# A change to a kernel

A Trainium2 kernel in raw Bass. Each change is traced through the code before it is run; then its result is given, and at the end why.

## The inputs

From the reference program:

~~~python
kernel_name = 'mk_perceiver_d1_seqx_r4_2d76fa'
~~~

The reference program's inputs, by name, type and shape:

~~~text
x: float32 [64, 32, 256]
ctx_1024: float32 [64, 257, 256]
L0_xattn_w_q: float32 [256, 1024]
L0_xattn_w_k: float32 [256, 1024]
L0_xattn_w_v: float32 [256, 1024]
L0_xattn_w_o: float32 [1024, 256]
L0_attn_Wq: float32 [256, 256]
L0_attn_Wk: float32 [256, 256]
L0_attn_Wv: float32 [256, 256]
L0_attn_Wo: float32 [256, 256]
L0_attn_bo: float32 [256]
L0_ffn_w_gate: float32 [704, 256]
L0_ffn_w_up: float32 [704, 256]
L0_ffn_w_down: float32 [256, 704]
~~~

## The kernel

This version passes the check below. Parts that the changes do not touch are left out, as marked.

~~~python
from contextlib import ExitStack
import concourse.bass as bass
from concourse import mybir
P = 128
ALU = mybir.AluOpType
ACT = mybir.ActivationFunctionType
F32 = mybir.dt.float32
U32 = mybir.dt.uint32
BF16 = mybir.dt.bfloat16
AX_X = mybir.AxisListType.X
LN_EPS = 1e-5
MASK_ADD = -10000.0
# ... lines 13 to 20 left out
class Chain:
    def __init__(self, eng, sem, per_tile):
        self.eng, self.sem, self.per_tile = eng, sem, per_tile
    def begin(self, tile):
        self.base, self.n = tile * self.per_tile, 0
    def __call__(self, ins):
        self.n += 1
        assert self.n <= self.per_tile
        ins.then_inc(self.sem, 1)
        self.eng.wait_ge(self.sem, self.base + self.n)
    def later(self, ins):
        self.n += 1
        ins.then_inc(self.sem, 1)
    def sync(self):
        self.eng.wait_ge(self.sem, self.base + self.n)
    def end(self):
        assert self.n == self.per_tile, (self.n, self.per_tile)
def perceiver_layer(nc, x, ctx_1024, xw_q, xw_k, xw_v, xw_o, sw_q, sw_k, sw_v, sw_o, sb_o,
                    w_gate, w_up, w_down, out):
    B, SQ, D = x.shape
    SK = ctx_1024.shape[1]
    XI = xw_q.shape[1]
    F = w_gate.shape[0]
    H = 16
    XD, SD = XI // H, D // H
    N = B * SQ
    T = N // P
    BT = P // SQ
    KD = D // P
    XP = XI // P
    FC = -(-F // P)
    FR = F - (FC - 1) * P
    NB, FB = D // QBLK, F // QBLK
    HG = P // SQ
# ... lines 55 to 70 stand in the diff
        ident = sb("ident", [P, P])
        xwq = sb("xwq", [P, KD, XI])
        xwk = sb("xwk", [P, KD, XI])
        xwv = sb("xwv", [P, KD, XI])
        xwo = sb("xwo", [P, XP, D])
        swq, swk, swv, swo = (sb(n, [P, KD, D]) for n in ("swq", "swk", "swv", "swo"))
        bo_rows = sb("bo_rows", [P, D])
        wgT = sb("wgT", [P, KD, F])
        wuT = sb("wuT", [P, KD, F])
        wdT = sb("wdT", [P, FC, D])
        neg_half = sb("neg_half", [P, T])
        key_mask = sb("key_mask", [P, SK])
# ... lines 83 to 88 stand in the diff
        NS = T - 1 - W0
        WB = -(-NBLK // NS)
        WS = WB * QBLK
        w_raw = sb("w_raw", [P, NS * WS])
        w_cur, w_pow, w_xn = sb("w_cur", [P, WS]), sb("w_pow", [P, WS]), sb("w_xn", [P, WS])
        w_amax, w_scale, w_inv = sb("w_amax", [P, WB]), sb("w_scale", [P, WB]), sb("w_inv", [P, WB])
        s_dw, s_wq = sem("weight_steps"), sem("weight_slice_quantised")
        needs_all_keys = sb("needs_all_keys", [P, 1], mybir.dt.int32)
# ... lines 97 to 99 left out
        a_v = sb("a_v", [P, H, SD + 1])
# ... lines 101 to 108 left out
        SLAB = BT * SK * D // P
        wt_bank = (bank[2], bank[3], bank45[:, 0, :], bank45[:, 1, :], bank67[:, 1, :])
# ... lines 111 to 117 left out
        for c0 in range(0, FC, 2):
            for rows, cs in ((P, [c for c in (c0, c0 + 1) if F - c * P >= P]),
                             (FR, [c for c in (c0, c0 + 1) if F - c * P < P])):
                if cs:
                    groups.append(([(w_down_at + k * F + c * P, rows, P, (i * KD + k) * P)
                                    for i, c in enumerate(cs) for k in range(KD)], rows, len(cs) * D,
                                   wdT[0:rows, cs[0]:cs[-1] + 1, :].rearrange("p c d -> p (c d)")))
        def statistics(part, step):
# ... lines 126 to 129 left out
            nc.vector.tensor_scalar(n_ve[:, t0:t1], n_mv[:, t0:t1, 1], LN_EPS, None, ALU.add).then_inc(s_n_ve, 1)
# ... lines 131 to 151 left out
        def cross_attention():
            with ExitStack() as st1:
                def psb(name, shape, dt=F32):
                    return st1.enter_context(nc.sbuf_tensor("x_" + name, shape, dt))
                NAT = 3
                c_first = psb("keys_in_rows", [P, NAT, D])
                crows = psb("first_keys", [P, KD, T - NAT, BT, SQ])
                call = psb("first_keysT", [P, KD, T - NAT, BT, SQ])
# ... lines 160 to 164 left out
                kb = psb("k_blocks", [P, XP, BT, 2, SQ])
                v = psb("v", [P, XI])
                pr = psb("probs", [P, H, SQ])
                pm, psum_, pinv = psb("pmax", [P, H]), psb("psum", [P, H]), psb("pinv", [P, H])
                pT = psb("probsT", [P, H, SQ])
                oT = psb("oT", [P, XP, BT, SQ])
# ... lines 171 to 182 left out
                s_const, s_const_ready = sem("const_steps"), sem("const_ready")
# ... lines 184 to 196 left out
                s_s, s_sh, s_e, s_p = sem("scores"), sem("shifted"), sem("exp_ready"), sem("probsT_ready")
# ... lines 198 to 206 left out
                ctx_heads = ctx_1024.rearrange("(t f) s d -> f s t d", f=BT)
                ctx_blocks = ctx_1024.rearrange("(t f) s d -> s t f d", f=BT)
                KB = KD * P // 32
                ctx_slabs = ctx_1024.rearrange("b s d -> (b s d)").rearrange("(t p n) -> p t n", t=T, p=P)
                def sp_program(sp):
# ... lines 212 to 214 left out
                    def load_key_rows(part):
                        t0, t1 = NPARTS[part]
                        for f in range(BT):
# ... lines 218 to 262 left out
                def pool_program(pool):
                    def masks():
# ... lines 265 to 267 left out
                        for g in range(HG):
                            rows = slice(g * SQ, (g + 1) * SQ)
                            step(nc.gpsimd.affine_select(out=key_mask[rows, :], in_=key_mask[rows, :],
# ... lines 271 to 275 left out
                    def blanks():
                        if w_down_at + KD * F < w_raw.shape[1]:
                            nc.gpsimd.memset(w_raw[:, w_down_at + KD * F:], 0.0)
                        step(nc.gpsimd.memset(head_rows[:], 1.0))
# ... lines 280 to 285 left out
                        nc.gpsimd.memset(a_v[:], 1.0).then_inc(s_clear, 1)
                        nc.gpsimd.memset(f_hqT[:], 0.0).then_inc(s_clear, 1)
                        nc.gpsimd.memset(key_copies[:], 0.0)
                        step(nc.gpsimd.memset(causal_rows[:], 0.0))
                        step(nc.gpsimd.affine_select(out=causal_rows[0:SQ], in_=causal_rows[0:SQ],
                                                     compare_op=ALU.is_ge, fill=NEG_HUGE, base=0,
                                                     pattern=[[0, BT], [1, SQ]], channel_multiplier=-1))
                        step(nc.gpsimd.affine_select(out=key_copies[:], in_=key_copies[:],
                                                     compare_op=ALU.not_equal, fill=1.0, base=0,
                                                     pattern=[[0, H], [1, SQ]], channel_multiplier=-1))
                        step(nc.gpsimd.affine_select(out=head_rows[:], in_=head_rows[:], compare_op=ALU.is_ge,
# ... lines 297 to 303 stand in the diff
                                            base=0, pattern=[[-1, P]], channel_multiplier=1)
                    step(nc.gpsimd.memset(neg_half[:], -0.5))
                    for part, (t0, t1) in enumerate(PARTS):
                        pool.wait_ge(s_ve, part + 1)
                        nc.gpsimd.tensor_tensor(rstd[:, t0:t1], ve[:, t0:t1], neg_half[:, t0:t1],
                                                ALU.pow).then_inc(s_rstd, 1)
                        if part == 0:
                            masks()
                            blanks()
# ... lines 313 to 315 left out
                def pe_program(pe):
                    def turn(t):
# ... lines 318 to 321 left out
                        if isinstance(t, int) and t < NAT:
                            pe.wait_ge(s_c0[0 if t == 0 else 1], 16 * BT)
# ... lines 324 to 327 left out
                    def project_q(t):
                        if not (isinstance(t, int) and t == 0):
                            pe.wait_ge(s_x1, t)
                        for j in range(XP):
                            for k in range(KD):
                                last = nc.tensor.matmul(bank67[:, j // 4, (j % 4) * P:(j % 4 + 1) * P],
# ... lines 334 to 344 left out
                    def scores(t):
# ... lines 346 to 348 left out
                        for j in range(XP):
                            for b in range(BT):
                                last = nc.tensor.matmul(bank[0][b * SQ:(b + 1) * SQ, j * 2 * SQ:(j + 1) * 2 * SQ],
                                                        qT[:, j, b * SQ:(b + 1) * SQ],
                                                        kb[:, j, b].rearrange("p h k -> p (h k)"),
                                                        start=True, stop=True, tile_position=(0, b * SQ))
                        last.then_inc(s_s, 1)
                    def project_v(t, last_o):
                        if last_o is not None:
                            pe.wait_ge(s_oc, last_o)
                        for half in range(2):
                            for k in range(KD):
                                last = nc.tensor.matmul(bank45[:, half, :], xcT[:, KD + k, :],
# ... lines 362 to 364 left out
                    def weigh(t, spread):
                        pe.wait_ge(s_p, t + 1)
                        pe.wait_ge(s_vc, t + 1)
                        if spread is not None:
                            pe.wait_ge(s_kc, spread + 1)
                            pe.wait_ge(s_kca, spread + 1)
                        for h in range(H):
                            j, half = h // 2, (h % 2) * XD
                            for b in range(BT):
                                rows = slice(b * SQ, (b + 1) * SQ)
                                last = nc.tensor.matmul(bank2345[half:half + XD, b, j * SQ:(j + 1) * SQ],
                                                        v[rows, h * XD:(h + 1) * XD], pT[rows, h, :],
                                                        start=True, stop=True, tile_position=(b * SQ, half))
                        last.then_inc(s_o, 1)
                    def output(t):
                        pe.wait_ge(s_oc, t + 1)
                        for j in range(XP):
                            last = nc.tensor.matmul(bank67[:, 0, 0:D], oT[:, j].rearrange("p b q -> p (b q)"),
# ... lines 383 to 425 left out
                    for n, (parts, rows, width, dst) in enumerate(groups):
# ... lines 427 to 438 left out
                def act_program(act):
# ... lines 440 to 447 left out
                    def copy_q(t):
                        act.wait_ge(s_q, t + 1)
                        act.wait_ge(s_qu, t + 1)
                        nc.scalar.copy(qT[:].rearrange("p (a j) n -> p a (j n)", a=2), bank67[:]).then_inc(s_qc, 1)
# ... lines 452 to 454 left out
                    def copy_v(t):
                        act.wait_ge(s_v, t + 1)
                        nc.scalar.copy(v[:].rearrange("p (a n) -> p a n", a=2), bank45[:]).then_inc(s_vc, 1)
                    def copy_o(t):
                        act.wait_ge(s_o, t + 1)
                        nc.scalar.copy(oT[:].rearrange("p j b q -> p b j q"),
                                       bank2345[:, :, 0:XP * SQ].rearrange("p b (j q) -> p b j q", q=SQ))\
# ... lines 462 to 467 left out
                    def spread_k(t):
                        act.wait_ge(s_k, t + 1)
                        for i in range(2):
                            rows = slice(i * XD, (i + 1) * XD)
                            last = nc.scalar.copy(kb[rows, 4:8, :, i, :].rearrange("p j b k -> p (j b) k"),
                                                  bank[3][rows, :].rearrange("p (n k) -> p n k", k=SQ))
# ... lines 474 to 487 left out
                    for part, (t0, t1) in enumerate(KPARTS):
# ... lines 489 to 503 left out
                    for n, (parts, rows, width, dst) in enumerate(groups):
                        act.wait_ge(s_wt, n + 1)
                        nc.scalar.copy(dst, wt_bank[n % len(wt_bank)][0:rows, 0:width]).then_inc(s_wtc, 1)
                def dve_program(dve):
# ... lines 508 to 512 left out
                    def spread_k(t):
                        dve.wait_ge(s_k, t + 1)
                        for i in range(2):
                            rows = slice(i * XD, (i + 1) * XD)
                            last = nc.vector.tensor_copy(kb[rows, 0:4, :, i, :].rearrange("p j b k -> p (j b) k"),
                                                         bank[2][rows, :].rearrange("p (n k) -> p n k", k=SQ))
                        last.then_inc(s_kc, 1)
                    def softmax_shift(t):
                        dve.wait_ge(s_s, t + 1)
                        step(nc.vector.scalar_tensor_tensor(
                            out=pr[:], in0=bank[0][:].rearrange("p (h k) -> p h k", h=H), scalar=XD ** -0.5,
                            in1=key_mask[:, 0:SQ].unsqueeze(1).to_broadcast([P, H, SQ]),
                            op0=ALU.mult, op1=ALU.add))
                        step(nc.vector.tensor_reduce(pm[:], pr[:], AX_X, ALU.max))
                        nc.vector.tensor_tensor(pr[:], pr[:], pm[:].unsqueeze(2).to_broadcast([P, H, SQ]),
                                                ALU.subtract).then_inc(s_sh, 1)
                    def watch_queries(t):
                        dve.wait_ge(s_qc, t + 1)
                        nc.vector.tensor_reduce(q_red[:], qT[:], AX_X, ALU.max,
# ... lines 532 to 534 left out
                    def watch_context(t):
                        dve.wait_ge(s_sl, 16 * t + 16)
                        slab_step.begin(t)
                        nc.vector.tensor_reduce(c_red[:], slab[:], AX_X, ALU.max,
# ... lines 539 to 542 left out
                    def softmax_divide(t):
                        dve.wait_ge(s_e, t + 1)
                        step(nc.vector.tensor_reduce(psum_[:], pr[:], AX_X, ALU.add))
                        step(nc.vector.reciprocal(pinv[:], psum_[:]))
                        step(nc.vector.tensor_tensor(pr[:], pr[:], pinv[:].unsqueeze(2).to_broadcast([P, H, SQ]),
# ... lines 548 to 550 left out
                    def add_residual(t):
                        dve.wait_ge(s_y, t + 1)
                        nc.vector.tensor_tensor(tile_of(xall, t), bank67[:, 0, 0:D], tile_of(xall, t),
                                                ALU.add).then_inc(s_x1, 1)
# ... lines 555 to 565 left out
                    def row_statistics(part):
# ... lines 567 to 574 left out
                        start(nc.vector.tensor_scalar(ve[:, t0:t1], mv[:, t0:t1, 1], LN_EPS, None, ALU.add))
                        dve.sem_inc(s_ve, 1)
                    def tile_step(t, residual, context, rows, spread, slice_):
# ... lines 578 to 586 left out
                        if rows:
# ... lines 588 to 596 left out
                    start = Chain(dve, s_ln, 3 * len(PARTS))
                    step = Chain(dve, s_d, 2 + 1 + 3)
                    slab_step = Chain(dve, s_dc, 1)
                    w_step = Chain(dve, s_dw, 9)
# ... lines 601 to 612 left out
                    nc.vector.tensor_tensor(wk_abs[:, 0, :], wk_abs[:, 0, :], wk_abs[:, 1, :], ALU.add)\
# ... lines 614 to 643 left out
                    fin = Chain(dve, s_fin, 5)
# ... lines 645 to 649 left out
                    n_step = Chain(dve, s_n, 2)
# ... lines 651 to 655 left out
                    fin(nc.vector.tensor_reduce(tops[0:XP, 1:2], bank[0][0:XP, 0:2], AX_X, ALU.max))
# ... lines 657 to 662 left out
                    fin(nc.vector.tensor_reduce(tops_all[:], bank[1][0:1, 0:2 * P].rearrange("p (i n) -> p i n", n=P),
                                                AX_X, ALU.max))
# ... lines 665 to 673 left out
        def all_keys():
            with ExitStack() as st1:
                def psb(name, shape, dt=F32):
                    return st1.enter_context(nc.sbuf_tensor("g_" + name, shape, dt))
# ... lines 678 to 694 left out
                qz = psb("q_padded", [P, H, SQ])
# ... lines 696 to 698 left out
                neg_max = psb("neg_max", [P, H // HG])
                esum = psb("exp_sum", [P, H // HG])
                einv = psb("exp_inv", [P, H // HG])
# ... lines 702 to 724 left out
                G = H // HG
# ... lines 726 to 728 left out
                keys = bank45
# ... lines 730 to 754 left out
                def pe_program(pe):
                    with failed(pe):
# ... lines 757 to 766 left out
                        with pe.Fori(0, B) as b:
# ... lines 768 to 783 left out
                            for n in range(NKV):
                                if n >= 2:
                                    pe.wait_ge(s_kvc, b * NKV + n)
                                for k in range(KD):
                                    if n < XP:
                                        last = nc.tensor.matmul(bank45[:, n % 2, 0:SK], xwk[:, k, n * P:(n + 1) * P],
                                                                ctxT[:, k, :], start=(k == 0), stop=(k == KD - 1))
                                    else:
                                        c, half = divmod(n - XP, 2)
                                        m = crows(c)
                                        last = nc.tensor.matmul(bank45[0:m, n % 2, 0:VH],
# ... lines 795 to 800 left out
                            def scores(g):
                                for r in range(HG):
                                    h = g * HG + r
                                    last = nc.tensor.matmul(bank[1 + g % 2][r * SQ:(r + 1) * SQ, 0:SK], qz[:, h, :],
                                                            kT[:, h // 2, :], start=True, stop=True,
                                                            tile_position=(0, r * SQ))
                                last.then_inc(s_s, 1)
                            scores(0)
                            for g in range(G):
# ... lines 810 to 818 left out
                                for r in range(HG):
                                    h = g * HG + r
                                    half = (h % 2) * XD
                                    for c in range(KC):
                                        m = crows(c)
                                        last = nc.tensor.matmul(
                                            bank67[half:half + XD, 0, (h // 2) * SQ:(h // 2 + 1) * SQ],
                                            v[0:m, c, h * XD:(h + 1) * XD], pT[0:m, g % 2, c, r * SQ:(r + 1) * SQ],
                                            start=(c == 0), stop=(c == KC - 1), tile_position=(0, half))
# ... lines 828 to 830 left out
                            for j in range(XP):
                                last = nc.tensor.matmul(bank67[0:SQ, 1, 0:D], oT[:, j, :], xwo[:, j, :],
                                                        start=(j == 0), stop=(j == XP - 1))
                            last.then_inc(s_y, 1)
                def act_program(act):
                    with failed(act):
# ... lines 837 to 843 left out
                        with act.Fori(0, B) as b:
                            act.wait_ge(s_ct, b + 2)
                            nc.scalar.copy(ctxT[:], keys[:, :, 0:SK]).then_inc(s_cc, 1)
                            for n in range(NKV):
                                act.wait_ge(s_kv, b * NKV + n + 1)
                                if n < XP:
                                    nc.scalar.copy(kT[:, n, :], bank45[:, n % 2, 0:SK]).then_inc(s_kvc, 1)
                                else:
                                    c, half = divmod(n - XP, 2)
                                    m = crows(c)
                                    nc.scalar.copy(v[0:m, c, half * VH:(half + 1) * VH],
                                                   bank45[0:m, n % 2, 0:VH]).then_inc(s_kvc, 1)
                            for g in range(G):
                                act.wait_ge(s_m, b * G + g + 1)
                                nc.scalar.activation(sc[:, g % 2, :], sc[:, g % 2, :], ACT.Exp,
                                                     bias=neg_max[:, g:g + 1], scale=1.0,
# ... lines 860 to 866 left out
                            nc.scalar.copy(oT[:], bank67[:, 0, 0:XP * SQ].rearrange("p (j q) -> p j q", j=XP))\
# ... lines 868 to 870 left out
                            nc.scalar.copy(y[:], bank67[0:SQ, 1, 0:D]).then_inc(s_yc, 1)
                        act.wait_ge(s_n_shift, 3)
                def dve_program(dve):
                    with failed(dve):
                        dve.wait_ge(s_xl, 16)
                        step = Chain(dve, s_ln, T)
# ... lines 877 to 883 left out
                        nc.vector.tensor_scalar(ve[:], mv[:, :, 1], LN_EPS, None, ALU.add).then_inc(s_ve, 1)
# ... lines 885 to 893 left out
                        step = Chain(dve, s_gd, 3 * G)
                        with dve.Fori(0, B) as b:
                            step.begin(b)
                            dve.wait_ge(s_q, b + 1)
                            for half in range(2):
                                rows = slice(half * XD, (half + 1) * XD)
                                nc.vector.tensor_copy(
                                    qz[rows, :, :].rearrange("p (j o) q -> p o j q", o=2)[:, half],
                                    bank[0][rows, 0:XP * SQ].rearrange("p (j q) -> p j q", j=XP)).then_inc(s_qc, 1)
                            for g in range(G):
                                dve.wait_ge(s_s, b * G + g + 1)
                                step(nc.vector.scalar_tensor_tensor(out=sc[:, g % 2, :], in0=bank[1 + g % 2][:, 0:SK],
                                                                    scalar=XD ** -0.5, in1=key_mask[:],
                                                                    op0=ALU.mult, op1=ALU.add))
                                nc.vector.tensor_reduce(neg_max[:, g:g + 1], sc[:, g % 2, :], AX_X, ALU.max,
# ... lines 909 to 916 left out
                        nc.vector.tensor_tensor(xall[:].rearrange("p t d -> p (t d)"),
                                                xall[:].rearrange("p t d -> p (t d)"),
                                                xnT[:].rearrange("p k n -> p (k n)"), ALU.add).then_inc(s_x1, 1)
# ... lines 920 to 924 left out
                        n_step = Chain(dve, s_n, 1)
                        n_step.begin(2)
                        statistics(2, n_step)
                        shifts(dve, 2)
                return sp_program, pool_program, pe_program, act_program, dve_program
        def rest():
            with ExitStack() as st2:
                def psb(name, shape, dt=F32):
                    return st2.enter_context(nc.sbuf_tensor(name, shape, dt))
# ... lines 934 to 940 stand in the diff
                a_inv = psb("a_inv", [P, H])
                a_o = psb("a_o", [P, D])
                a_oT = psb("a_oT", [P, KD, P])
                a_res = psb("a_res", [P, D])
                f_stats, f_mv, f_ve, f_rstd = psb("f_stats", [P, 6]), psb("f_mv", [P, 2]), psb("f_ve", [P, 1]), \
                    psb("f_rstd", [P, 1])
                f_xn = psb("f_xn", [P, D])
                f_grid_x = psb("f_grid_x", [P, D])
# ... lines 949 to 958 left out
                s_a = sem("a_dve_steps")
                s_fx, s_f = sem("x_dve_steps"), sem("f_dve_steps")
                s_n_xn = sem("n_xn_ready")
                s_n_xt, s_n_xc = sem("n_xn_turned"), sem("n_xnT_ready")
                s_a_qk, s_a_qc, s_a_kb = sem("a_qk_projected"), sem("a_qT_ready"), sem("a_kblocks_ready")
                s_a_v, s_a_vc = sem("a_v_projected"), sem("a_v_ready")
                s_a_s, s_a_sh, s_a_e = sem("a_scores"), sem("a_shifted"), sem("a_exp_ready")
# ... lines 966 to 975 left out
                s_f_g, s_f_u, s_f_th, s_f_h = sem("f_gate"), sem("f_up"), sem("f_tanh_ready"), sem("f_hidden_ready")
                s_f_hq, s_f_ht, s_f_hc = sem("f_hq_ready"), sem("f_hq_turned"), sem("f_hqT_ready")
                s_f_d, s_f_out, s_stored = sem("f_down"), sem("f_out_ready"), sem("out_stored")
                A_STEPS, X_STEPS, F_STEPS = 2, 1 + 2 + 1 + 3 + 2, 2 + 3 + 2
                def steps(eng, step):
                    for t in range(-1, 3):
                        step(t, True, t >= 0, t >= 1, t >= 2, False)
                    with eng.Fori(3, T - 1) as t:
# ... lines 984 to 989 stand in the diff
                    sp.sem_inc(s_stored, 16)
                    with sp.Fori(0, T) as t:
                        sp.wait_ge(s_f_out, t + 2)
                        sp.dma_start(out_dram[:, bass.ds(t, 1), :].rearrange("p o d -> p (o d)"),
                                     f_out[:]).then_inc(s_stored, 16)
                    sp.wait_ge(s_stored, 16 * T + 16)
                def pool_program(pool):
                    def root(ve, rstd, ready, done, t):
                        pool.wait_ge(ready, t + 1)
                        nc.gpsimd.tensor_tensor(rstd[:], ve[:], neg_half[:, 0:1], ALU.pow).then_inc(done, 1)
                    def rescale_x(t):
# ... lines 1001 to 1003 left out
                        nc.gpsimd.tensor_tensor(f_xq[:].rearrange("p (n e) -> p n e", e=QBLK),
                                                f_xn[:].rearrange("p (n e) -> p n e", e=QBLK),
                                                f_scale_x[:].unsqueeze(2).to_broadcast([P, NB, QBLK]),
                                                ALU.mult).then_inc(s_f_xq, 1)
                    def residual(t):
                        pool.wait_ge(s_x2, t + 1)
                        nc.gpsimd.tensor_tensor(a_res[:], xall[:, bass.ds(t, 1), :].rearrange("p o d -> p (o d)"),
                                                bo_rows[:], ALU.add).then_inc(s_a_res, 1)
                    def step(t, project, attend, norm, gate, down):
                        if norm:
                            root(f_ve, f_rstd, s_f_ve, s_f_rstd, t - 1)
                        if attend:
                            residual(t)
                        if norm:
                            rescale_x(t - 1)
                    pool.wait_ge(s_load, 16 * 5)
# ... lines 1020 to 1035 stand in the diff
                            pe.wait_ge(s_a_sh, shifted)
                        if turned is not None:
                            pe.wait_ge(s_n_xc, turned)
                        pe.wait_ge(s_f_hq, t + 1)
                        for c in range(FC):
                            m = P if c < FC - 1 else FR
                            last = nc.tensor.transpose(h_bank[c // 4][0:m, (c % 4) * P:(c % 4 + 1) * P],
                                                       f_hq[:, c * P:c * P + m], ident[:])
                        last.then_inc(s_f_ht, 1)
# ... lines 1045 to 1050 left out
                    def down_product(t, gated):
                        pe.wait_ge(s_f_hc, t + 1)
                        pe.wait_ge(s_f_out, t + 1)
                        if gated is not None:
# ... lines 1055 to 1059 left out
                    def turn_xq(t, projected):
# ... lines 1061 to 1065 left out
                        for k in range(KD):
                            last = nc.tensor.transpose(bank67[:, 1, k * P:(k + 1) * P], f_xq[:, k * P:(k + 1) * P],
                                                       ident[:])
                        last.then_inc(s_f_xt, 1)
                    def gate_up(t, added):
# ... lines 1071 to 1073 left out
                        if added is not None:
                            pe.wait_ge(s_f_out, added)
                        for w, dst, done in ((wgT, bank45, s_f_g), (wuT, bank67, s_f_u)):
                            for k in range(KD):
                                for c0, c1 in ((0, 512), (512, F)):
                                    last = nc.tensor.matmul(dst[:, c0 // 512, 0:c1 - c0], f_xqT[:, k, :],
                                                            w[:, k, c0:c1], start=(k == 0), stop=(k == KD - 1))
                            last.then_inc(done, 1)
                    def values(t):
                        pe.wait_ge(s_x2, t + 1)
# ... lines 1084 to 1098 stand in the diff
                                                        n_xnT[:, k, :], start=(k == 0), stop=(k == KD - 1))
                        last.then_inc(s_a_qk, 1)
                    def project_v(t, hidden):
                        if hidden is not None:
                            pe.wait_ge(s_f_h, hidden)
                        for k in range(KD):
                            last = nc.tensor.matmul(bank67[:, 1, D:2 * D], n_xnT[:, k, :], swv[:, k, :],
                                                    start=(k == 0), stop=(k == KD - 1))
# ... lines 1107 to 1119 left out
                    def step(t, project, attend, norm, gate, down):
                        if attend:
                            scores(t)
                        if gate:
                            turn_xq(t - 2, attend)
                        if norm:
                            output(t - 1)
                        if project:
                            turn_xn(t + 1)
                        if gate:
                            gate_up(t - 2, t - 2 if down else None)
# ... lines 1131 to 1137 stand in the diff
                            down_product(t - 3, t - 1 if gate else None)
                        if project:
                            project_v(t + 1, t - 1 if gate else None)
                        if attend:
                            turn_o(t)
                    pe.wait_ge(s_load, 16 * 5)
                    steps(pe, step)
                def act_program(act):
# ... lines 1146 to 1153 left out
                    def normalise_n(t):
# ... lines 1155 to 1159 left out
                        nc.scalar.activation(n_xn[:], xall[:, bass.ds(t, 1), :].rearrange("p o d -> p (o d)"),
                                             ACT.Identity, bias=n_shift[:, bass.ds(t, 1)],
                                             scale=n_rstd[:, bass.ds(t, 1)]).then_inc(s_n_xn, 1)
# ... lines 1163 to 1165 left out
                    def exp(t):
                        act.wait_ge(s_a_sh, t + 1)
                        nc.scalar.activation(a_s[:], a_s[:], ACT.Exp).then_inc(s_a_e, 1)
                    def copy_xq(t):
                        act.wait_ge(s_f_xt, t + 1)
                        nc.scalar.copy(f_xqT[:], turned(bank67[:, 1, :], KD)).then_inc(s_f_xc, 1)
                    def tanh(t):
                        act.wait_ge(s_f_g, t + 1)
                        nc.scalar.activation(f_th[:], bank45[:].rearrange("p a n -> p (a n)")[:, 0:F], ACT.Tanh,
                                             scale=0.5).then_inc(s_f_th, 1)
                    def grid(scaled, out, ready, done, t):
                        act.wait_ge(ready, t + 1)
                        nc.scalar.activation(out, scaled, ACT.Square, scale=GRID_SLOPE).then_inc(done, 1)
# ... lines 1179 to 1188 stand in the diff
                        nc.scalar.copy(a_v[:, :, 0:SD], bank67[:, 1, D:2 * D].rearrange("p (h d) -> p h d", h=H))\
                            .then_inc(s_a_vc, 1)
                    def copy_oT(t):
                        act.wait_ge(s_a_ot, t + 1)
                        nc.scalar.copy(a_oT[:], turned(bank[0][:, :], KD)).then_inc(s_a_otc, 1)
                    def step(t, project, attend, norm, gate, down):
                        if project:
                            normalise_n(t + 1)
                        if gate:
                            copy_xq(t - 2)
                        if gate and not attend:
                            tanh(t - 2)
                        if project:
                            copy_xn(t + 1)
                        if attend:
                            exp(t)
                        if gate and attend:
                            tanh(t - 2)
                        if norm:
                            grid(f_xn[:], f_grid_x[:], s_f_xs, s_f_xg, t - 1)
                        if down:
                            copy_h(t - 3)
                        if project:
                            copy_qk(t + 1)
                        if gate:
                            grid(f_hn[:], f_grid[:], s_f_hs, s_f_hg, t - 2)
                        if project:
                            copy_v(t + 1)
                        if attend:
                            copy_oT(t)
                    steps(act, step)
                def dve_program(dve):
                    dve.sem_inc(s_x2, 1)
                    dve.sem_inc(s_f_out, 1)
                    a_step = Chain(dve, s_a, A_STEPS)
                    x_step = Chain(dve, s_fx, X_STEPS)
                    f_step = Chain(dve, s_f, F_STEPS)
                    def tile_of(t):
                        return xall[:, bass.ds(t, 1), :].rearrange("p o d -> p (o d)")
                    def blocks(a):
                        return a.rearrange("p (n e) -> p n e", e=QBLK)
                    def add_out(t):
                        dve.wait_ge(s_f_d, t + 1)
# ... lines 1232 to 1242 stand in the diff
                            dve.wait_ge(s_a_res, t)
# ... lines 1244 to 1250 stand in the diff
                            dve.sem_inc(s_x2, 1)
                            x_step(nc.vector.bn_stats(f_stats[:], tile_of(t - 1)))
                            dve.sem_inc(s_f_st, 1)
                            x_step(nc.vector.bn_aggr(f_mv[:], f_stats[:]))
                            nc.vector.tensor_scalar(f_ve[:], f_mv[:, 1:2], LN_EPS, None, ALU.add).then_inc(s_f_ve, 1)
                        if attend:
                            dve.wait_ge(s_a_e, t + 1)
                            nc.vector.transpose(a_sT[:], a_s[:]).then_inc(s_a_st, 1)
                        if norm:
                            if gate:
# ... lines 1261 to 1267 left out
                        if gate:
                            f_step.begin(t - 2)
                            dve.wait_ge(s_f_th, t - 1)
                            f_step.later(nc.vector.scalar_tensor_tensor(
                                out=f_h[:], in0=f_th[:], scalar=1.0,
                                in1=bank45[:].rearrange("p a n -> p (a n)")[:, 0:F], op0=ALU.add, op1=ALU.mult))
                        if norm:
                            dve.wait_ge(s_f_xg, t)
                            to_grid(nc, x_step, f_xn[:], f_grid_x[:])
                        if gate:
                            f_step.sync()
                            dve.wait_ge(s_f_u, t - 1)
                            f_step.later(nc.vector.scalar_tensor_tensor(
                                out=f_h[:], in0=f_h[:], scalar=0.5,
                                in1=bank67[:].rearrange("p a n -> p (a n)")[:, 0:F], op0=ALU.mult, op1=ALU.mult))
                        if norm:
                            from_grid(nc, x_step, f_xn[:], f_grid_x[:])
                        if gate:
                            f_step.sync()
                            dve.sem_inc(s_f_h, 1)
                            f_step.later(nc.vector.tensor_reduce(f_amax[:], blocks(f_h[:]), AX_X, ALU.max,
                                                                 apply_absolute_value=True))
                        if norm:
# ... lines 1291 to 1293 left out
                        if gate:
                            f_step.sync()
                            f_step(nc.vector.tensor_scalar(f_scale[:], f_amax[:], 1.0 / 6.0, 1e-12, ALU.mult, ALU.max))
                            f_step(nc.vector.reciprocal(f_inv[:], f_scale[:]))
                            in_units(nc, blocks(f_h[:]), f_inv[:], FB, blocks(f_hn[:]), s_f_hs)
                        if attend:
                            dve.wait_ge(s_a_o, t + 1)
                            heads = bank[1][:, 0:H * (SD + 1)].rearrange("p (h d) -> p h d", h=H)
                            a_step(nc.vector.reciprocal(a_inv[:].unsqueeze(2), heads[:, :, SD:SD + 1]))
                            nc.vector.tensor_tensor(a_o[:].rearrange("p (h d) -> p h d", h=H), heads[:, :, 0:SD],
# ... lines 1304 to 1320 stand in the diff
        stages = cross_attention(), all_keys(), rest()
        with nc.Block() as block:
            @block.sync
            def _(sp):
                for sp_program, _, _, _, _ in stages:
                    sp_program(sp)
            @block.gpsimd
            def _(pool):
                for _, pool_program, _, _, _ in stages:
# ... lines 1330 to 1342 left out
def block_scales(nc, step, w, amax, scale, inv):
    step(nc.vector.tensor_reduce(amax, w, AX_X, ALU.max, apply_absolute_value=True))
    step(nc.vector.tensor_scalar(scale, amax, 1.0 / 6.0, 1e-12, ALU.mult, ALU.max))
    step(nc.vector.reciprocal(inv, scale))
def scale_blocks(nc, step, w, xn, amax, scale, inv, nb):
    block_scales(nc, step, w, amax, scale, inv)
    step(nc.vector.tensor_tensor(xn, w, inv.unsqueeze(2).to_broadcast([P, nb, QBLK]), ALU.mult))
def take_exponents(nc, step, xn, p2):
    step.sync()
    step.later(nc.vector.tensor_scalar(p2.bitcast(U32), xn.bitcast(U32), EXPONENT_BITS, None, ALU.bitwise_and))
def take_magic(nc, step, p2):
    step.sync()
    step.later(nc.vector.tensor_scalar(p2, p2, 1.0, ROUND_MAGIC, ALU.max, ALU.mult))
def add_magic(nc, step, xn, p2):
    step.sync()
    step.later(nc.vector.scalar_tensor_tensor(out=xn, in0=xn, scalar=BELOW_ONE, in1=p2, op0=ALU.mult, op1=ALU.add))
def subtract_magic(nc, step, xn, p2):
    step.sync()
    step.later(nc.vector.tensor_tensor(xn, xn, p2, ALU.subtract))
def in_units(nc, w, inv, nb, out, done):
    nc.vector.scalar_tensor_tensor(out=out, in0=w, scalar=BELOW_ONE,
                                   in1=inv.unsqueeze(2).to_broadcast([P, nb, QBLK]),
                                   op0=ALU.mult, op1=ALU.mult).then_inc(done, 1)
def to_grid(nc, step, xn, square):
    step.later(nc.vector.scalar_tensor_tensor(out=xn, in0=square, scalar=GRID_BASE, in1=xn,
                                              op0=ALU.add, op1=ALU.subtract))
def from_grid(nc, step, xn, square):
    step.sync()
    step.later(nc.vector.scalar_tensor_tensor(out=xn, in0=square, scalar=GRID_BASE, in1=xn,
                                              op0=ALU.add, op1=ALU.subtract))
def rescale(nc, step, xn, scale, nb, out, done):
    step.sync()
    nc.vector.tensor_tensor(out, xn, scale.unsqueeze(2).to_broadcast([P, nb, QBLK]), ALU.mult).then_inc(done, 1)
def round_blocks(nc, step, xn, p2, scale, nb, out, done):
# ... lines 1377 to 1380 left out
    rescale(nc, step, xn.rearrange("p (n e) -> p n e", e=QBLK), scale, nb, out, done)
# ... lines 1382 to 1384 left out
def kernel(**inputs):
# ... lines 1386 to 1395 left out
    for i, (shape, dtype) in enumerate(_OUTS):
# ... lines 1397 to 1402 left out
~~~

## The check

Each version is built for the chip and then run in the instruction-level simulator with its race detector on. The run must end, and the outputs must be finite and agree with the reference within bounds. A version can fail by a data race, a semaphore race, a deadlock, NaN or inf, wrong values, a read of memory that it has not written, or a refusal by the build. The simulator fills memory that was never written with NaN and refuses most reads of bytes that still belong to an earlier tile.

## Change 1, to the kernel above

~~~diff
--- before.py
+++ after.py
@@ -55,16 +55,18 @@
     KC = -(-SK // P)
     KR = SK - (KC - 1) * P
     HT = P // SD
+    RG = 2
+    RR = P // RG
+    RH = RR // SD
+    GH = H // RG
     with ExitStack() as ctx:
         def sb(name, shape, dt=F32):
             return ctx.enter_context(nc.sbuf_tensor(name, shape, dt))
         def sem(name):
             return ctx.enter_context(nc.semaphore(name))
-        bank = [ctx.enter_context(nc.psum_tensor(f"bank{i}", [P, 512], F32)) for i in range(2)]
-        bank2345 = ctx.enter_context(nc.psum_tensor("bank2345", [P, 4, 512], F32))
-        bank += [bank2345[:, 0, :], bank2345[:, 1, :]]
-        bank45 = bank2345[:, 2:4, :]
-        bank67 = ctx.enter_context(nc.psum_tensor("bank67", [P, 2, 512], F32))
+        banks = ctx.enter_context(nc.psum_tensor("bank", [P, 8, 512], F32))
+        bank = [banks[:, i, :] for i in range(4)]
+        bank2345, bank45, bank67 = banks[:, 2:6, :], banks[:, 4:6, :], banks[:, 6:8, :]
         x_dram = x.rearrange("b s d -> (b s) d").rearrange("(t p) d -> p t d", p=P)
         out_dram = out.rearrange("b s d -> (b s) d").rearrange("(t p) d -> p t d", p=P)
         y_scratch = nc.dram_tensor("y_scratch", (N, D), F32, kind="Internal").ap()
@@ -83,6 +85,7 @@
         causal_rows = sb("causal_rows", [P, BT, SQ], BF16)
         key_copies = sb("key_copies", [P, H, SQ], BF16)
         head_rows = sb("head_rows", [P, HT])
+        turn_rows = head_rows[:, 0:RH]
         xall = sb("xall", [P, T, D])
         NBLK = 2 * FC * NB + KD * FB
         W0 = 2
@@ -297,7 +300,12 @@
                                                      fill=0.0, base=0, pattern=[[-SD, HT]], channel_multiplier=1))
                         step(nc.gpsimd.affine_select(out=head_rows[:], in_=head_rows[:], compare_op=ALU.is_ge,
                                                      fill=0.0, base=SD - 1, pattern=[[SD, HT]], channel_multiplier=-1))
-                    step = Chain(pool, s_const, 8 + HG + 2 + 2 - 1)
+                        n = HT // 2
+                        while n >= RH:
+                            step(nc.gpsimd.tensor_tensor(head_rows[:, 0:n], head_rows[:, 0:n], head_rows[:, n:2 * n],
+                                                         ALU.add))
+                            n //= 2
+                    step = Chain(pool, s_const, 8 + HG + 2 + 2 - 1 + (HT // RH).bit_length() - 1)
                     step.begin(0)
                     step(nc.gpsimd.memset(ident[:], 0.0))
                     nc.gpsimd.affine_select(out=ident[:], in_=ident[:], compare_op=ALU.not_equal, fill=1.0,
@@ -934,7 +942,7 @@
                 n_xn = psb("n_xn", [P, D])
                 n_xnT = psb("n_xnT", [P, KD, P])
                 a_qT = psb("a_qT", [P, KD, P])
-                a_kb = psb("a_kblocks", [P, KD, BT, HT, SQ])
+                a_kb = psb("a_kblocks", [P, KD, BT, RH, SQ])
                 a_s = psb("a_s", [P, H, SQ])
                 a_sT = psb("a_sT", [P, H, SQ])
                 a_m = psb("a_m", [P, H])
@@ -984,6 +992,9 @@
                         step(t, True, True, True, True, True)
                     for t in range(T - 1, T + 3):
                         step(t, False, t < T, t <= T, t <= T + 1, True)
+                score_at = 512 - GH * SQ
+                score_bank = banks[:, 2:2 + RG, score_at:512]
+                heads_as_scored = [j * HT + g * RH + i for g in range(RG) for j in range(KD) for i in range(RH)]
                 h_bank = (bank[2], bank[0][:, 2 * P:])
                 down_bank = bank45[:, 1, 2 * P:2 * P + D]
                 def sp_program(sp):
@@ -1020,16 +1031,22 @@
                     steps(pool, step)
                 def pe_program(pe):
                     def scores(t):
-                        nc.tensor.matmul(bank[2][:], causal_rows[:].rearrange("p b q -> p (b q)"),
-                                         key_copies[:].rearrange("p h k -> p (h k)"), start=True, stop=False)
-                        pe.wait_ge(s_a_kb, t + 1)
-                        pe.wait_ge(s_a_qc, t + 1)
+                        for g in range(RG):
+                            if g == 1:
+                                pe.wait_ge(s_a_kb, t + 1)
+                                pe.wait_ge(s_a_qc, t + 1)
+                            nc.tensor.matmul(score_bank[:, g, :], causal_rows[:].rearrange("p b q -> p (b q)"),
+                                             key_copies[:, 0:GH, :].rearrange("p h k -> p (h k)"),
+                                             start=True, stop=False)
                         for j in range(KD):
                             for b in range(BT):
-                                last = nc.tensor.matmul(bank[2][b * SQ:(b + 1) * SQ, j * HT * SQ:(j + 1) * HT * SQ],
-                                                        a_qT[:, j, b * SQ:(b + 1) * SQ],
-                                                        a_kb[:, j, b].rearrange("p h k -> p (h k)"),
-                                                        start=False, stop=(j == KD - 1), tile_position=(0, b * SQ))
+                                for g in range(RG):
+                                    rows = slice(g * RR, (g + 1) * RR)
+                                    last = nc.tensor.matmul(
+                                        score_bank[b * SQ:(b + 1) * SQ, g, j * RH * SQ:(j + 1) * RH * SQ],
+                                        a_qT[rows, j, b * SQ:(b + 1) * SQ],
+                                        a_kb[rows, j, b].rearrange("p h k -> p (h k)"),
+                                        start=False, stop=(j == KD - 1), tile_position=(g * RR, b * SQ))
                         last.then_inc(s_a_s, 1)
                     def turn_h(t, shifted, turned):
                         if shifted is not None:
@@ -1084,15 +1101,17 @@
                         pe.wait_ge(s_a_vc, t + 1)
                         pe.wait_ge(s_a_st, t + 1)
                         pe.sem_inc(s_a_begun, 1)
-                        for h in range(H):
+                        for n, h in enumerate(heads_as_scored):
                             for b in range(BT):
                                 rows = slice(b * SQ, (b + 1) * SQ)
                                 last = nc.tensor.matmul(bank[1][rows, h * (SD + 1):(h + 1) * (SD + 1)],
-                                                        a_sT[rows, h, :], a_v[rows, h, :], start=True, stop=True,
+                                                        a_sT[rows, n, :], a_v[rows, h, :], start=True, stop=True,
                                                         tile_position=(b * SQ, b * SQ))
                         last.then_inc(s_a_o, 1)
-                    def project_qk(t):
+                    def project_qk(t, shifted):
                         pe.wait_ge(s_n_xc, t + 1)
+                        if shifted is not None:
+                            pe.wait_ge(s_a_sh, shifted)
                         for c, (w, j) in enumerate(((swq, 0), (swq, 1), (swk, 0), (swk, 1))):
                             for k in range(KD):
                                 last = nc.tensor.matmul(bank[3][:, c * P:(c + 1) * P], w[:, k, j * P:(j + 1) * P],
@@ -1131,7 +1150,7 @@
                         if down:
                             turn_h(t - 3, t + 1 if attend else None, t + 2 if project else None)
                         if project:
-                            project_qk(t + 1)
+                            project_qk(t + 1, t + 1 if attend else None)
                         if attend:
                             values(t)
                         if down:
@@ -1179,10 +1198,10 @@
                     def copy_qk(t):
                         act.wait_ge(s_a_qk, t + 1)
                         nc.scalar.mul(a_qT[:], turned(bank[3][:, :], KD), D ** -0.5).then_inc(s_a_qc, 1)
-                        for h in range(HT):
+                        for i in range(RH):
                             last = nc.scalar.activation(
-                                a_kb[:, :, :, h, :], bank[3][:, KD * P:].rearrange("p (j b k) -> p j b k", j=KD, b=BT),
-                                ACT.Copy, scale=head_rows[:, h:h + 1])
+                                a_kb[:, :, :, i, :], bank[3][:, KD * P:].rearrange("p (j b k) -> p j b k", j=KD, b=BT),
+                                ACT.Copy, scale=turn_rows[:, i:i + 1])
                         last.then_inc(s_a_kb, 1)
                     def copy_v(t):
                         act.wait_ge(s_a_v, t + 1)
@@ -1232,11 +1251,13 @@
                         dve.wait_ge(s_stored, 16 * t + 16)
                         nc.vector.tensor_tensor(f_out[:], down_bank, tile_of(t), ALU.add).then_inc(s_f_out, 1)
                     def step(t, project, attend, norm, gate, down):
+                        last_gate = gate and not norm
                         if attend:
                             a_step.begin(t)
                             dve.wait_ge(s_a_s, t + 1)
-                            a_scores = bank[2][:].rearrange("p (h k) -> p h k", h=H)
-                            a_step.later(nc.vector.tensor_reduce(a_m[:], a_scores, AX_X, ALU.max))
+                            a_scores = score_bank.rearrange("p g (n k) -> p g n k", k=SQ)
+                            a_top = a_m[:].rearrange("p (g n) -> p g n", g=RG)
+                            a_step.later(nc.vector.tensor_reduce(a_top, a_scores, AX_X, ALU.max))
                         if norm:
                             x_step.begin(t - 1)
                             dve.wait_ge(s_a_y, t)
@@ -1244,7 +1265,8 @@
                             x_step.later(nc.vector.tensor_tensor(tile_of(t - 1), bank[1][:, 0:D], a_res[:], ALU.add))
                         if attend:
                             a_step.sync()
-                            nc.vector.tensor_tensor(a_s[:], a_scores, a_m[:].unsqueeze(2).to_broadcast([P, H, SQ]),
+                            nc.vector.tensor_tensor(a_s[:].rearrange("p (g n) k -> p g n k", g=RG), a_scores,
+                                                    a_top.unsqueeze(3).to_broadcast([P, RG, GH, SQ]),
                                                     ALU.subtract).then_inc(s_a_sh, 1)
                         if norm:
                             x_step.sync()
@@ -1304,17 +1326,17 @@
                                                     a_inv[:].unsqueeze(2).to_broadcast([P, H, SD]),
                                                     ALU.mult).then_inc(s_a_oc, 1)
                             a_step.end()
-                        if down and (attend or not gate):
+                        if down and not last_gate:
                             add_out(t - 3)
                         if gate:
                             dve.wait_ge(s_f_hg, t - 1)
                             to_grid(nc, f_step, f_hn[:], f_grid[:])
                             from_grid(nc, f_step, f_hn[:], f_grid[:])
-                            if down and not attend:
+                            if last_gate:
                                 dve.wait_ge(s_f_ht, t - 2)
                             rescale(nc, f_step, blocks(f_hn[:]), f_scale[:], FB, blocks(f_hq[:]), s_f_hq)
                             f_step.end()
-                        if down and gate and not attend:
+                        if last_gate:
                             add_out(t - 3)
                     steps(dve, step)
                 return sp_program, pool_program, pe_program, act_program, dve_program
~~~

### Trace

1. Hunks, in order.
 - Constants: `RG`, `RR`, `RH`, `GH` are added, and one `psum_tensor` `bank` of [P, 8, 512] replaces `bank0`, `bank1`, `bank2345`, `bank67`.
 - `turn_rows = head_rows[:, 0:RH]`.
 - `blanks()`: GpSimd folds `head_rows`; the `s_const` total grows.
 - `a_kb`: head dim HT becomes RH.
 - `score_bank` (banks 2 and 3, upper columns) and `heads_as_scored` are added.
 - PE `scores`: two row groups into two banks.
 - PE `values`: order and `a_sT` index. `project_qk`: a wait on `s_a_sh`, plus its call.
 - ACT `copy_qk`: RH copies using `turn_rows`.
 - DVE: score reduce and subtract on a [P, RG, GH, SQ] view.
 - DVE: `add_out` is placed by `last_gate` instead of `attend`.

2. Shapes. `project_qk` writes four P-wide blocks, two per weight, into `bank[3]`, so KD = 2 and D = 256. H = 16 gives SD = 16 and HT = 8. `bank[2]` viewed as H by SQ over 512 columns gives SQ = 32, BT = 4. Hence RR = 64, RH = 4, GH = 8, `score_at` = 512 − 256 = 256. `score_bank` is columns 256:512 of banks 2 and 3.

3. PSUM space and names. 8 × 512 × 4 bytes = 16 KiB per partition, exactly the whole PSUM; the old tensors were 1+1+4+2 banks. `bank[i]` for i = 0..3, `bank45` = 4:6 and `bank67` = 6:8 name the same banks as before. `bank[0]`, `bank[1]`, `bank67` and `bank2345` become views. The uses `bank67[:].rearrange("p a n -> p (a n)")` and `bank[0][:]` have the same form that `bank45` and `bank[2]`, already views, had. Every 512-column slice is one 2 KiB bank.

4. Does the fold build the right selector, and does the count agree? Before it `head_rows[p, h]` = 1 for 16h ≤ p ≤ 16h+15. The loop starts at n = 4: columns 0:4 += columns 4:8, then n = 2 < 4 ends it. One step. The constant adds `(8 // 4).bit_length() - 1` = 1. `turn_rows[p, i]` is then 1 exactly where (p//16) % 4 = i. The second `affine_select` goes through `step(...)`, which waits on its semaphore before the add, so no stale read between Pool cores. The add is elementwise in SBUF with an exactly aliased output, legal on GpSimd. Lines 313-315 are left out, and so is what publishes the constants; the fold comes before those lines inside `blanks()`, and the chain wait completes it.

5. `copy_qk`: for i = 0..3, output `a_kb[:, :, :, i, :]` is [P, 2, 4, 32], and input `bank[3][:, 256:512]` split j = 2, b = 4, k = 32 matches. Every element of the smaller `a_kb` is written before `s_a_kb` rises on the last copy. ACT is strict FIFO, and `last` is the final copy.

6. Head arithmetic. Partition p of chunk j belongs to head 8j + p//16. For rows 64g..64g+63 that is 8j + 4g + i. The matmul with `a_kb[rows, j, b]` (64 rows, 4 × 32 columns) writes columns j·128 + i·32 of group g, so slot n = 8g + 4j + i. `heads_as_scored` lists `j * HT + g * RH + i` in g, j, i order: position 0..3 are heads 0..3, position 4..7 heads 8..11, position 8 is head 4, position 15 is head 15. Rows outside head i are zeroed, so each score sums only its 16 dims. `values` reads `a_sT[rows, n, :]` against `a_v[rows, h, :]` and writes column h. The output order is unchanged.

7. Can two row tiles meet in one bank? The PSUM page of the Trainium skill says two TensorE writes from different row tiles of one tiling mode into one bank × quadrant collide. Here g = 0, position (0, 32b), always goes to bank 2; g = 1, position (64, 32b), to bank 3. Start partitions 0/64 for K = 64 and output partitions 32b agree with the positions. The mask matmuls have full K and belong to no 64-row tile.

8. Accumulation bits. The mask with `start=True` in bank 2 clears that whole bank, then sets columns 256:512 in all four quadrants; likewise bank 3. All later matmuls use `start=False` on those columns and add. The mask uses `key_copies[:, 0:GH, :]`, 256 columns, the same causal pattern for every head. No other group is open: `project_qk` in bank 3 had finished, since its result was already copied.

9. Bank 3 is newly shared. Does the g = 1 mask hit it while ACT reads q and k? At g = 1 PE first waits `s_a_kb` and `s_a_qc` ≥ t+1, after every copy. The g = 0 mask runs earlier but only in bank 2. Its previous reader there, `copy_h`, is covered by `down_product`'s `pe.wait_ge(s_f_hc, t + 1)` in the previous step; before any down step, the previous scores are covered by the new `s_a_sh` wait.
 Next, `project_qk(t+1)` overwrites bank 3 while DVE may still read scores: `pe.wait_ge(s_a_sh, t + 1)` closes that, since the subtract is the last score read and carries the increment. `turn_h` on bank 2 waits `s_a_sh` too. At t = T no attend exists, but PE waited for `s_a_sh` ≥ T in step T−1's `turn_h`. `turn_xn`'s bank is in left-out lines; `turn_h` waiting on `s_n_xc` suggests a bank it shares with `h_bank`, and nothing printed puts it in bank 3.

10. Does that wait deadlock? Step 0: `scores(0)`, `turn_xn(1)`, `project_qk(1, 1)`; DVE does reduce and subtract after `s_a_s` ≥ 1. Middle t: between reduce and subtract DVE needs `s_a_y` ≥ t, from `output(t-1)`, earlier in PE's step, and `s_a_res` from Pool. Neither needs `project_qk(t+1)`. At t = −1 the argument is None. No cycle.

11. DVE operands. The reduce input [P, 2, 8, 32] gives `a_top` [P, 2, 8] over `a_m`'s 16 columns. The subtract has one PSUM input, an SBUF broadcast, and `a_s` split g, n. Three free dims at most. The advanced-details page of the Trainium skill says trn2 reads several PSUM banks in one instruction. `a_step.sync()` stands between reduce and subtract.

12. `add_out` move. Old late placement: t = T and T+1. New: `last_gate` is true only at T+1, where norm is false. At t = T, `add_out(T-3)` now waits `s_f_d` ≥ T−2 before `to_grid`. `down_product(T-3)` needs `s_f_hc` and `s_f_out` ≥ T−2, and `s_f_h` ≥ T−1, which DVE raises before `add_out` in that step; `s_f_out` is 1 plus the adds through T−4, met. ACT reaches `copy_h(T-3)` after `tanh(T-2)` and the `f_xn` grid, whose DVE inputs precede `add_out`. No cycle shows.
 Is the overwrite of `f_hq` still ordered without the `s_f_ht` wait at T? `s_f_d` rises after `turn_h(T-3)` on PE, where matmuls complete in order, so yes. At T+1 the wait `s_f_ht` ≥ T−1 matches `turn_h(T-2)`.

13. Weighing. No fault stands. The riskiest new access is the second score group in bank 3, closed by `pe.wait_ge(s_a_kb, t + 1)` going in and `pe.wait_ge(s_a_sh, shifted)` coming out. Remaining doubt rests on the left-out bank of `turn_xn`. The forecast is a pass.

Verdict before the run: it passes the check (chance of passing: 86 in 100).

### Result

The version passed the check. It also gave the right result on a Trainium2 chip.

## Why change 1 passed

A near version failed with a data race:

~~~text
PsumBankConflict: PSUM bank conflict (core 0): PE WRITE(bank) and the earlier DVE READ(bank) both use PSUM bank 0, partitions 0-31, and nothing orders them: the earlier instruction is DVE instruction #458 and engine PE is only synchronized with DVE instructions through #457.
Prior Instruction I-3579 : DVE TensorReduce wait:S[a_scores]>=1 out=[dt.float32@a_m_set:[[16, 128], [1, 16]]] in=[dt.float32@bank_set+384:[[4096, 128], [512, 4], [32, 4], [1, 32]]] op=AluOpType.max axis=AxisListType.X  update:S[a_dve_steps]++1
[cut]
~~~

From that version to this one:

~~~diff
--- before.py
+++ after.py
@@ -56,6 +56,7 @@
     KR = SK - (KC - 1) * P
     HT = P // SD
-    RG = P // 32
-    RH = 32 // SD
+    RG = 2
+    RR = P // RG
+    RH = RR // SD
     GH = H // RG
     with ExitStack() as ctx:
@@ -993,5 +994,5 @@
                         step(t, False, t < T, t <= T, t <= T + 1, True)
                 score_at = 512 - GH * SQ
-                score_bank = banks[:, 0:RG, score_at:512]
+                score_bank = banks[:, 2:2 + RG, score_at:512]
                 heads_as_scored = [j * HT + g * RH + i for g in range(RG) for j in range(KD) for i in range(RH)]
                 h_bank = (bank[2], bank[0][:, 2 * P:])
@@ -1032,5 +1033,5 @@
                     def scores(t):
                         for g in range(RG):
-                            if g == 3:
+                            if g == 1:
                                 pe.wait_ge(s_a_kb, t + 1)
                                 pe.wait_ge(s_a_qc, t + 1)
@@ -1041,10 +1042,10 @@
                             for b in range(BT):
                                 for g in range(RG):
-                                    rows = slice(g * 32, (g + 1) * 32)
+                                    rows = slice(g * RR, (g + 1) * RR)
                                     last = nc.tensor.matmul(
                                         score_bank[b * SQ:(b + 1) * SQ, g, j * RH * SQ:(j + 1) * RH * SQ],
                                         a_qT[rows, j, b * SQ:(b + 1) * SQ],
                                         a_kb[rows, j, b].rearrange("p h k -> p (h k)"),
-                                        start=False, stop=(j == KD - 1), tile_position=(g * 32, b * SQ))
+                                        start=False, stop=(j == KD - 1), tile_position=(g * RR, b * SQ))
                         last.then_inc(s_a_s, 1)
                     def turn_h(t, shifted, turned):
~~~

The easiest place to break is the wider set of banks that DVE reads as scores while PE moves on. `score_bank = banks[:, 2:2 + RG, score_at:512]` with `RG = 2` confines scores to banks 2 and 3. PE's next writes there wait for the subtract, the last score read: `turn_h` by `pe.wait_ge(s_a_sh, shifted)`, `project_qk` by the new line of the same form.

The near version had `RG = P // 32` = 4 and `banks[:, 0:RG, score_at:512]`, so scores lay in banks 0 to 3. Its message agrees: offset 384, `[512, 4]` banks, four heads of 32 keys. The reduce, DVE #458, read bank 0, and PE wrote bank 0 knowing DVE only through #457. The message does not name the PE instruction. `turn_xn(1)` is likely: at tile 0 it follows `scores(0)` and precedes `project_qk(1, 1)`, whose wait would cover later PE writes such as `turn_o(0)`. Its body is left out.

The rule is in the message and on the PSUM page: two engines on one bank and quadrant need an order, even at different columns. Before the change scores used only bank 2, behind `turn_h`'s wait.

The trace in hindsight. Step 9 decided it: it took the reuse of banks 2 and 3 one writer at a time and named a wait for each: `s_a_kb`, `s_a_qc` or `s_f_hc` for the ACT reads before the scores are written, and `s_a_sh` for the DVE reads after. Steps 7 and 8 also bear on it, by keeping the two row groups in separate banks and the accumulation intact. Recounted: 256 score columns per bank, one fold step, slot 8g + 4j + i, and `s_f_out` reaching T − 2 before `down_product(T-3)`. Step 9 left the bank of `turn_xn` open because its lines are left out, and step 4 rested on left-out lines for publishing the constants. The pass settles both for the checker, and the near message makes bank 0 likely for `turn_xn`.

To carry over. When a change spreads a matmul result over more PSUM banks, list for each added bank the next PE write in issue order and find the wait that puts it after the other engine's last read. Disjoint columns within a bank do not replace that wait.
